# Masked cross-attention over 6404 context rows, then a gated expert feed-forward

A Trainium2 kernel in raw Bass, and a series of changes to it. Each change is traced through the code, then its result is given.

The sync queue loads `x`, the weights and the mask rows, and the scalar queue loads the context from tile 4 on in the four pieces of `CTX_CUTS`. The tensor engine turns the context up to four tiles at a time over 13 chunks into banks 0 and 1, while the scalar engine copies the chunks out and squares the projected keys for norm bounds. The vector engine folds the mask rows into per-tile flags, and a few small matmuls turn these into `plan`, the list and number of key tiles that the attention loops visit. If the bound on the scores is too large, an `If(general)` branch computes true row maxima; the feed-forward then runs 23 slot tiles with three staged weight buffers. Engines are ordered by hand-written semaphore counts.

## The inputs

The reference program's inputs, by name, type and shape:

~~~text
x: float32 [1, 1024, 128]
ctx_1024: float32 [1, 6404, 128]
mask_BxSxS2_bk1: bool [1, 1024, 6404]
L0_xattn_Wq: float32 [128, 128]
L0_xattn_bq: float32 [128]
L0_xattn_Wk: float32 [128, 128]
L0_xattn_bk: float32 [128]
L0_xattn_Wv: float32 [128, 128]
L0_xattn_bv: float32 [128]
L0_xattn_Wo: float32 [128, 128]
L0_xattn_bo: float32 [128]
L0_ffn_gate_w: float32 [8, 128]
L0_ffn_w1: float32 [512, 8, 128]
L0_ffn_b1: float32 [8, 512]
L0_ffn_w2: float32 [128, 8, 512]
L0_ffn_b2: float32 [8, 128]
~~~

## The kernel

This version passes the check below. Parts that the changes do not touch are left out, as marked.

~~~python
import concourse.bass as bass
from concourse import mybir
from contextlib import ExitStack
F32 = mybir.dt.float32
BF16 = mybir.dt.bfloat16
U8 = mybir.dt.uint8
U16 = mybir.dt.uint16
I32 = mybir.dt.int32
U32 = mybir.dt.uint32
ACT = mybir.ActivationFunctionType
ALU = mybir.AluOpType
AX = mybir.AxisListType
P = 128
S, D, H = 1024, 128, 16
HD = D // H
S2 = 6404
E, F = 8, 512
QT = S // P
FT = F // P
T = -(-S2 // P)
PAD = T * P - S2
KW = T * P
SCALE = float(HD) ** -0.5
BIG = 2.0 ** 100
EPS = 1e-5
MASK_CUTS = [(0, 36), (36, T)]
MASK_ROWS = [(0, 2)] + [(t, t + 1) for t in range(2, QT)]
GATE_STEPS = 13
XE = E + 1
PAIRS = 2 * S
NT = (PAIRS - E) // P + E
ROW = D + 2
XS_CUTS = [(0, 2), (2, 8), (8, 16), (16, NT)]
WST = 1032
COMBOS = [(0, 0), (1, 0), (2, 0), (0, 1), (1, 1), (0, 2), (1, 2)]
Q_RUNS = [(0, 3, 0), (3, 2, 1), (5, 2, 2)]
KEY_RUNS = [(8, 3), (32, 2), (48, 2)]
KEY_DMAS = 2 * len(KEY_RUNS)
G = H // 2
CHUNKS = -(-T // 4)
BF16_ONES = 1.0 + 0x3F80 / 2.0 ** 23
BOUND = 40.0
CTX_CUTS = [(4, 12), (12, 24), (24, 36), (36, T)]
ALL = 255.0 * P
def build(nc, x, ctx_in, mask, Wq, bq, Wk, bk, Wv, bv, Wo, bo, gate_w, w1, b1, w2, b2, out):
    with ExitStack() as es:
        def sb(name, shape, dt):
            return es.enter_context(nc.sbuf_tensor(name, shape, dt))
        def sem(name):
            return es.enter_context(nc.semaphore(name))
        kparts_dram = nc.dram_tensor("kparts_dram", (3, P, P), BF16, kind="Internal").ap()
        qparts_dram = nc.dram_tensor("qparts_dram", (len(COMBOS), P, S), BF16, kind="Internal").ap()
        xs_dram = nc.dram_tensor("xs_dram", (NT * P, ROW), F32, kind="Internal").ap()
        ys_dram = nc.dram_tensor("ys_dram", (PAIRS + 3 * P, D), F32, kind="Internal").ap()
# ... lines 55 to 187 left out
        slots_f = after[:, 1784:1800]
        oh_b = after[:, 1752:1784].bitcast(BF16)
        maskw = mask_u8[:, :, :].bitcast(I32)
        bank = es.enter_context(nc.psum_tensor("bank", [P, 8, 512], F32))
        maskT_ps = bank[:, 7, :].bitcast(BF16)
        b6 = bank[:, 6, :]
        pb = bank[:, 3, 256:512]
        sizes = bank[:, 4:6, :].rearrange("p a (t h) -> p (a t) h", h=H)
        names = ("x_in w_in row_in gate_in b1_in b2_in w1_in w2_in ctx_in ctxpad pad const ln sqrt xnT_ps xT_sb "
                 "q_ps q_sb qw qr qzero wt_ps wt_sb wtb_ps wtb_sb and_ cs_ps cs_sb pl_ps pl_sb plan_ready m_cb "
                 "m_kv m_kch m_kw m_kr m_mb m_qk m_red m_max m_fin m_finT m_finsb shift cb kv "
                 "kch kw kr vc mb mt mc vn acb ks_ps kp gen_ready qk ex pv ac u_ps u_dve cq_ps cq_sb at_ps x2s sqrt2 ln2 "
                 "gt gtexp gxr gmid rdy gT_ps gT_sb hps hact yps yacc b2ps outs vinit sp_at pool_at dve_at pe_at hs "
# ... lines 201 to 209 left out
        def _(sp):
            sp.dma_start(x_sb[:, :, :], x.rearrange("a (p t) d -> p (a t) d", t=QT)).then_inc(s["x_in"], 16)
            for i, w in enumerate((Wq, Wk, Wv, Wo)):
                sp.dma_start(wraw[:, i, :], w).then_inc(s["w_in"], 16)
            for i, b in enumerate((bq, bk, bv, bo)):
                sp.dma_start(brow[0:1, i, :], b.rearrange("(a n) -> a n", a=1)).then_inc(s["row_in"], 16)
            m = mask.rearrange("a (p t) k -> p (a t) k", t=QT)
            def mask_rows(b, j0, j1):
                c0, c1 = MASK_CUTS[b]
                k0 = max(c0 * P, PAD)
                for t0, t1 in MASK_ROWS[j0:j1]:
                    sp.dma_start(mask_u8[:, t0:t1, k0:c1 * P], m[:, t0:t1, k0 - PAD:c1 * P - PAD]).then_inc(mask_in[b][t1 - 1], 16)
            mask_rows(0, 0, 7)
            mask_rows(1, 0, 7)
            sp.wait_ge(s["q_sb"], 4)
            for c, reps, part in Q_RUNS:
                sp.dma_start(qparts_dram[c:c + reps].rearrange("c p q -> p c q"),
                             qparts[:, part:part + 1, :].broadcast_to([P, reps, S])).then_inc(s["qw"], 16)
            sp.wait_ge(s["qw"], 16 * len(Q_RUNS))
            for half in range(2):
                for w in range(2):
                    sp.dma_start(qS[64 * w + 8:64 * w + 64, 4 * half:4 * half + 4, :],
                                 qparts_dram.rearrange("c (d g w) q -> w (c d) g q", d=HD, w=2)[w, :, 4 * half:4 * half + 4]).then_inc(s["qr"], 16)
            def key_rows(i, first, chain, written, read, copied):
                sp.wait_ge(chain, i * 4 + 4)
                sp.dma_start(kparts_dram.rearrange("c p k -> p c k"), kparts[:, :, :]).then_inc(written, 16)
                sp.wait_ge(written, i * 16 + 16 - 16 * first)
                sp.sem_inc(s["sp_at"], 1)
                sp.wait_ge(copied, i + 1)
                sp.sem_inc(s["sp_at"], 1)
                for w in range(2):
                    for row, parts in KEY_RUNS:
                        sp.dma_start(keys_in[64 * w + row:64 * w + row + HD * parts, :, :],
                                     kparts_dram.rearrange("c (d g w) k -> w (c d) g k", d=HD, w=2)[w, 0:HD * parts]).then_inc(read, 16)
            sp.wait_ge(s["plan_ready"], 1)
            n = sp.value_load(plan[0:1, 64:65], min_val=1, max_val=T)
            sp.wait_ge(s["gen_ready"], 1)
# ... lines 247 to 258 left out
            with sp.Fori(1, n + 1) as i:
                key_rows(i, 1, s["kch"], s["kw"], s["kr"], s["kc"])
            sp.wait_ge(s["mb"], partial + 1)
            sp.sem_inc(s["sp_at"], 1)
            sp.dma_start(w1raw, w1.rearrange("(a p) e d -> p a e d", p=P)).then_inc(s["w1_in"], 16)
            sp.dma_start(w2raw, w2).then_inc(s["w2_in"], 16)
            sp.wait_ge(s["fill"], 2)
            for b in range(3):
                sp.dma_start(xs_dram.rearrange("(j s) c -> s j c", s=P)[:, b:NT:3, :],
                             fill[:, b:b + 1, :].broadcast_to([P, len(range(b, NT, 3)), ROW])).then_inc(s["xs_fill"], 16)
            sp.wait_ge(s["scat"], 16 * 2 * QT)
            for k, (j0, j1) in enumerate(XS_CUTS):
                sp.dma_start(xs_sb[:, j0:j1, :], xs_dram.rearrange("(j s) c -> s j c", s=P)[:, j0:j1, :]).then_inc(xs_in[k], 16)
            for b in range(3):
                sp.wait_ge(y_out[b], 16 * len(range(b, NT, 3)))
            sp.dma_start(back[0].rearrange("p (t d) -> p t d", d=D), ys_dram[0:S, :].rearrange("(p t) d -> p t d", t=QT)).then_inc(s["acc0"], 16)
            sp.dma_start(back[1].rearrange("p (t d) -> p t d", d=D), ys_dram[S:2 * S, :].rearrange("(p t) d -> p t d", t=QT)).then_inc(s["acc1"], 16)
# ... lines 276 to 348 left out
            def tile_in(place, cb, projected, before, values=False):
                tile = pool.value_load(place, min_val=0, max_val=T - 1)
                pool.wait_ge(projected, before)
                if values:
                    pool.wait_ge(s["vn"], before)
                    nc.gpsimd.tensor_copy(keep[:, :], flags[:, 0, bass.ds(tile, 1)]).then_inc(s["kp"], 1)
                    pool.wait_ge(s["kp"], 2 * before + 1)
                    nc.gpsimd.tensor_tensor(bvk[:, :], bv_all[:, :], keep[:, :].broadcast_to([P, D]), ALU.mult).then_inc(s["kp"], 1)
                nc.gpsimd.tensor_copy(cT[:, :], ctx_sb[:, bass.ds(tile, 1), :].rearrange("p a d -> p (a d)")).then_inc(cb, 1)
                return tile
            def mask_tile(i, tile):
                pool.wait_ge(s["m_qk"], i * 16 + 17)
                nc.gpsimd.tensor_copy(mbf[:, :, :], mask_u8[:, :, bass.ds(tile * P, P)]).then_inc(s["m_mb"], 1)
# ... lines 362 to 418 left out
        def layer_norm(dve, xin, xout, scratch, done, sqrt_done):
            c = [0]
            def step(ins):
                c[0] += 1
                ins.then_inc(done, 1)
                dve.wait_ge(done, c[0])
# ... lines 425 to 436 left out
            nc.vector.scalar_tensor_tensor(xout, xout, 2.0, col(inv), ALU.mult, ALU.mult).then_inc(done, 1)
            nc.vector.tensor_scalar(t1, t1, 0.5, None, ALU.mult).then_inc(done, 1)
        def parts3(dve, dst, src, res, chain, base):
            nc.vector.tensor_copy(dst[0], src).then_inc(chain, 1)
            dve.wait_ge(chain, base + 1)
            nc.vector.tensor_tensor(res[0], src, dst[0], ALU.subtract).then_inc(chain, 1)
            dve.wait_ge(chain, base + 2)
            nc.vector.tensor_copy(dst[1], res[0]).then_inc(chain, 1)
            dve.wait_ge(chain, base + 3)
            nc.vector.tensor_tensor(dst[2], res[0], dst[1], ALU.subtract).then_inc(chain, 1)
        @block.vector
        def _(dve):
            dve.wait_ge(s["x_in"], 16)
            layer_norm(dve, x_sb[:, :, :], xn, sq, s["ln"], s["sqrt"])
            dve.wait_ge(s["const"], 11)
            nc.vector.tensor_reduce(headsel[:, :], identb[:, :].rearrange("p (d h) -> p h d", d=HD), axis=AX.X, op=ALU.max).then_inc(s["hs"], 1)
            qp = bank[:, 2:4, :].rearrange("p a b -> p (a b)")
            at = {"and": 0}
            def ors(b, t0, t1):
                c0, c1 = MASK_CUTS[b]
                words = slice(c0 * P // 4, c1 * P // 4)
                for t in range(t0, t1):
                    dve.wait_ge(mask_in[b][t], 16)
                    if t > 1:
                        dve.wait_ge(s["and_"], at["and"])
                    nc.vector.scalar_tensor_tensor(and_acc[:, words], maskw[:, 0, words] if t == 1 else and_acc[:, words], 1, maskw[:, t, words],
                                                   ALU.logical_shift_left, ALU.bitwise_or).then_inc(s["and_"], 1)
                    at["and"] += 1
            def numbers(b):
                c0, c1 = MASK_CUTS[b]
                dve.wait_ge(s["and_"], at["and"])
                nc.vector.tensor_copy(bits[b], and_acc[:, :].bitcast(U8)[:, c0 * P:c1 * P]).then_inc(s["acb"], 1)
            def key_flags(b):
                c0, c1 = MASK_CUTS[b]
                sums = bank[:, 3, c0:c1]
                dve.wait_ge(s["ks_ps"], b + 1)
                nc.vector.tensor_scalar(flags[:, 0, c0:c1], sums, ALL - 0.5, None, ALU.is_lt).then_inc(s["pl_sb"], 1)
                nc.vector.tensor_scalar(flags[:, 2, c0:c1], sums, 0.5, None, ALU.is_gt).then_inc(s["pl_sb"], 1)
                dve.wait_ge(s["pl_sb"], 3 * b + 1)
                nc.vector.scalar_tensor_tensor(flags[:, 1, c0:c1], sums, 0.5, flags[:, 0, c0:c1], ALU.is_gt, ALU.mult).then_inc(s["pl_sb"], 1)
            dve.wait_ge(s["pad"], 1)
            ors(0, 1, 5)
# ... lines 479 to 481 left out
            ors(0, 5, QT)
            numbers(0)
            dve.wait_ge(s["qn_ps"], 1)
            nc.vector.tensor_reduce(nmax[:, 0, :], bank[:, 2, 0:P].rearrange("p (t h) -> p h t", h=H), axis=AX.X, op=ALU.max).then_inc(s["bd"], 1)
            nc.vector.tensor_copy(bv_all[:, :], bank[:, 2, P:2 * P]).then_inc(s["kb_sb"], 1)
            ors(1, 1, QT)
            key_flags(0)
            numbers(1)
            dve.wait_ge(s["kn_ps"], 8)
            nc.vector.tensor_reduce(nmax[:, 1, :], sizes[:, 0:32, :].rearrange("p t h -> p h t"), axis=AX.X, op=ALU.max).then_inc(s["bd"], 1)
            key_flags(1)
            dve.wait_ge(s["pl_ps"], 1)
            nc.vector.tensor_scalar(tcol[0:T, 0:2], pb[0:T, 0:2], 0.5, None, ALU.is_gt).then_inc(s["pl_sb"], 1)
            nc.vector.tensor_scalar(tcol[0:T, 3:4], pb[0:T, 2:3], 0.5, None, ALU.is_lt).then_inc(s["pl_sb"], 1)
            dve.wait_ge(s["pl_sb"], 8)
            nc.vector.tensor_tensor(tcol[0:T, 4:5], tcol[0:T, 0:1], tcol[0:T, 3:4], ALU.subtract).then_inc(s["pl_sb"], 1)
            dve.wait_ge(s["pl_sb"], 9)
            nc.vector.tensor_tensor(tcol[0:T, 2:3], tcol[0:T, 4:5], tcol[0:T, 1:2], ALU.subtract).then_inc(s["pl_sb"], 1)
            dve.wait_ge(s["pl_ps"], 2)
            nc.vector.tensor_tensor(tprod[0:T, 0:3], pb[0:T, 4:7], tcol[0:T, 1:4], ALU.mult).then_inc(s["pl_sb"], 1)
            dve.wait_ge(s["pl_sb"], 11)
            nc.vector.tensor_reduce(tprod[0:T, 3:4], tprod[0:T, 0:3], axis=AX.X, op=ALU.add).then_inc(s["pl_sb"], 1)
            dve.wait_ge(s["pl_sb"], 12)
            nc.vector.scalar_tensor_tensor(hot[0:T, :], iota_s[0:T, :], tprod[0:T, 3:4], tcol[0:T, 0:1].broadcast_to([T, 64]), ALU.is_equal, ALU.mult).then_inc(s["pl_sb"], 1)
            dve.wait_ge(s["kn_ps"], CHUNKS)
            nc.vector.tensor_reduce(nmax[:, 2, :], sizes[:, 32:T, :].rearrange("p t h -> p h t"), axis=AX.X, op=ALU.max).then_inc(s["bd"], 1)
            dve.wait_ge(s["pl_ps"], 3)
            nc.vector.tensor_scalar(plan[0:1, 64:65], pb[0:1, 8:9], 1.0, None, ALU.max)
            nc.vector.tensor_copy(plan[0:1, 0:64], pb[0:1, 64:128]).then_inc(s["plan_ready"], 1)
            dve.wait_ge(s["plan_ready"], 1)
            tile0 = dve.value_load(plan[0:1, 0:1], min_val=0, max_val=T - 1)
            dve.wait_ge(s["cc_sb"], CHUNKS)
            nc.vector.tensor_copy(cT[:, :], ctx_sb[:, bass.ds(tile0, 1), :].rearrange("p a d -> p (a d)")).then_inc(s["cb"], 1)
            nc.vector.tensor_copy(keep[:, :], flags[:, 0, bass.ds(tile0, 1)]).then_inc(s["kp"], 1)
            nc.vector.tensor_scalar(bound[:, 4:5], pb[0:1, 8:9], 0.5, None, ALU.is_lt).then_inc(s["pl_sb"], 1)
            nc.vector.tensor_copy(bound[:, 6:7], pb[0:1, 10:11])
            dve.wait_ge(s["pl_sb"], 14)
            nc.vector.tensor_tensor(bound[:, 4:5], bound[:, 4:5], pb[0:1, 9:10], ALU.add).then_inc(s["pl_sb"], 1)
            dve.wait_ge(s["kb_sb"], 1)
            dve.wait_ge(s["kp"], 1)
            nc.vector.tensor_scalar(bvk[:, :], bv_all[:, :], keep[:, :], None, ALU.mult).then_inc(s["kp"], 1)
            dve.wait_ge(s["bd_ps"], 1)
            nc.vector.tensor_reduce(norms[:, 0:1], bank[0:H, 2, P:2 * P], axis=AX.X, op=ALU.max).then_inc(s["bd"], 1)
            nc.vector.tensor_reduce(norms[:, 1:2], bank[0:H, 2, 2 * P:4 * P], axis=AX.X, op=ALU.max).then_inc(s["bd"], 1)
            dve.wait_ge(s["bd"], 5)
            nc.vector.tensor_tensor(norms[:, 2:3], norms[:, 0:1], norms[:, 1:2], ALU.mult).then_inc(s["bd"], 1)
            n = dve.value_load(plan[0:1, 64:65], min_val=1, max_val=T)
            def key_parts(i, kv, projected, kch):
                dve.wait_ge(kv, projected)
                kt = b6[:, P:2 * P]
                nc.vector.tensor_scalar(kparts[:, 0, :], kt, qk_col[:, 1:2], None, ALU.add).then_inc(kch, 1)
                dve.wait_ge(kch, i * 4 + 1)
                nc.vector.scalar_tensor_tensor(kres[:, 0, :], kt, qk_col[:, 1:2], kparts[:, 0, :], ALU.add, ALU.subtract).then_inc(kch, 1)
                dve.wait_ge(kch, i * 4 + 2)
                nc.vector.tensor_copy(kparts[:, 1, :], kres[:, 0, :]).then_inc(kch, 1)
                dve.wait_ge(kch, i * 4 + 3)
                nc.vector.tensor_tensor(kparts[:, 2, :], kres[:, 0, :], kparts[:, 1, :], ALU.subtract).then_inc(kch, 1)
            def key_copy(i, read, copied):
                dve.wait_ge(read, i * 16 * KEY_DMAS + 16 * KEY_DMAS)
                nc.vector.tensor_copy(keys[:, :, :].bitcast(F32), keys_in[:, :, :].bitcast(F32)).then_inc(copied, 1)
            def parts(i):
                dve.wait_ge(s["kp"], 2 * i + 2)
                key_parts(i, s["kv"], i + 1, s["kch"])
                nc.vector.tensor_copy(vnext[:, :, HD:HD + 1], keep[:, :].rearrange("p (h a) -> p h a", h=1).broadcast_to([P, H, 1]))
                nc.vector.scalar_tensor_tensor(vnext[:, :, 0:HD], b6[:, 2 * P:3 * P].rearrange("p (h d) -> p h d", d=HD), keep[:, :],
                                               bvk[:, :].rearrange("p (h d) -> p h d", d=HD), ALU.mult, ALU.add).then_inc(s["vn"], 1)
            parts(0)
            dve.wait_ge(s["bd_ps"], 2)
            nc.vector.tensor_reduce(bound[:, 0:1], bank[0:1, 3, P:P + H], axis=AX.X, op=ALU.max).then_inc(s["bd"], 1)
            dve.wait_ge(s["bd_sqrt"], 1)
            nc.vector.tensor_scalar(bound[:, 2:3], bound[:, 1:2], BOUND / SCALE, None, ALU.is_le).then_inc(s["bd"], 1)
            dve.wait_ge(s["bd"], 8)
            nc.vector.scalar_tensor_tensor(bound[:, 3:4], bound[:, 1:2], -1.0, bound[:, 2:3], ALU.mult, ALU.mult).then_inc(s["bd"], 1)
            nc.vector.tensor_scalar(bound[:, 5:6], bound[:, 2:3], -1.0, 1.0, ALU.mult, ALU.add).then_inc(s["bd"], 1)
            dve.wait_ge(s["bd"], 10)
            nc.vector.tensor_copy(plan[0:1, 65:66], bound[:, 5:6])
            dve.wait_ge(s["pl_sb"], 15)
            nc.vector.scalar_tensor_tensor(plan[0:1, 66:67], bound[:, 6:7], bound[:, 5:6], bound[:, 4:5], ALU.mult, ALU.add).then_inc(s["gen_ready"], 1)
            dve.wait_ge(s["mt"], 2)
            nc.vector.tensor_copy(maskT[:, 0, :], maskT_ps).then_inc(s["mc"], 1)
            dve.wait_ge(s["bd_row"], 1)
            dve.wait_ge(s["rowkey"], len(COMBOS) + 4)
            nc.vector.tensor_tensor(shift_col[:, :], bank[:, 3, 64:65], shift_rows[:, :], ALU.mult).then_inc(s["bias"], 1)
            dve.wait_ge(s["gen_ready"], 1)
            general = dve.value_load(plan[0:1, 65:66], min_val=0, max_val=1)
            with dve.If(general):
                nc.vector.memset(rmax[:, :, :, :], -4.0 * BIG).then_inc(s["m_max"], 1)
                dve.sem_inc(s["m_kc"], 1)
                dve.wait_ge(s["k0_ps"], 2)
                dve.sem_inc(s["m_red"], 2)
                def key_parts_max(i):
                    key_parts(i, s["m_kv"], i + 2, s["m_kch"])
                key_parts_max(0)
                dve.wait_ge(s["bias"], 3)
                key_copy(0, s["m_kr"], s["m_kc"])
                with dve.Fori(0, n) as i:
                    for u in range(16):
                        t, hh = u // 2, u % 2
                        dve.wait_ge(s["m_qk"], i * 16 + u + 18)
                        if u == 0:
                            dve.wait_ge(s["m_max"], i + 1)
                        nc.vector.tensor_reduce(tmax[:, :, 4 * hh:4 * hh + 4, t], bank[:, 2 * hh:2 * hh + 2, :].rearrange("p w (g k) -> p w g k", k=P),
                                                axis=AX.X, op=ALU.max).then_inc(s["m_red"], 1)
                        if u == 3:
                            dve.wait_ge(s["m_kw"], i * 16 + 16)
                            key_parts_max(i + 1)
                    dve.wait_ge(s["m_red"], i * 16 + 18)
                    nc.vector.tensor_tensor(rmax[:, :, :, :], rmax[:, :, :, :], tmax[:, :, :, :], ALU.max).then_inc(s["m_max"], 1)
                    key_copy(i + 1, s["m_kr"], s["m_kc"])
                dve.wait_ge(s["m_max"], n + 1)
                m2 = rmax[:, :, :, :].rearrange("p w g t -> p (w g t)")
                nc.vector.tensor_scalar(mres[:, 0, :], m2, -BIG / 4, -1.0, ALU.max, ALU.mult).then_inc(s["m_fin"], 1)
                dve.wait_ge(s["m_fin"], 1)
                parts3(dve, [mparts[:, k, :] for k in range(3)], mres[:, 0, :], [mres[:, 1, :]], s["m_fin"], 1)
# ... lines 596 to 603 left out
                dve.wait_ge(s["kones"], 1)
                dve.wait_ge(s["m_kw"], n * 16 + 16)
                dve.sem_inc(s["dve_at"], 1)
                dve.wait_ge(s["m_mb"], n)
                dve.sem_inc(s["dve_at"], 1)
            def mask_in_bf16(i):
                tile = dve.value_load(plan[0:1, bass.ds(i, 1)], min_val=0, max_val=T - 1)
                dve.wait_ge(s["mt"], i + 1)
                nc.vector.tensor_copy(mbf[:, :, :], mask_u8[:, :, bass.ds(tile * P, P)]).then_inc(s["mb"], 1)
            def mask_copy(i):
                dve.wait_ge(s["mt"], i + 2)
                nc.vector.tensor_copy(maskT[:, bass.ds(i % 2, 1), :], maskT_ps.rearrange("p (a q) -> p a q", a=1)).then_inc(s["mc"], 1)
            def value_copy():
                nc.vector.tensor_copy(vcur[:, :, 0:HD + 1], vnext[:, :, :]).then_inc(s["vc"], 1)
            def add(i, k):
                dve.wait_ge(s["pv"], i * 8 + k + 5)
                dve.wait_ge(s["ac"], i * 8 + k + 2)
                a = accU[:, k // 2, 512 * (k % 2):512 * (k % 2) + 512]
                nc.vector.tensor_tensor(a, bank[:, 4 + k % 2, :], a, ALU.add).then_inc(s["ac"], 1)
# ... lines 623 to 658 left out
            for hf in range(2):
                dve.wait_ge(s["u_ps"], hf + 1)
                U = bank[:, 4 * hf:4 * hf + 4, :].rearrange("p t (k c) -> p (t k) c", c=32)
# ... lines 662 to 686 left out
            def step(ins):
                c[0] += 1
                ins.then_inc(s["gt"], 1)
                dve.wait_ge(s["gt"], c[0])
            def root_step(ins):
                d[0] += 1
                ins.then_inc(s["sqrt2"], 1)
            def root_wait():
                dve.wait_ge(s["sqrt2"], d[0])
# ... lines 696 to 733 left out
            def slot_step(ins, k):
                ins.then_inc(s["slot"], 1)
                dve.wait_ge(s["slot"], k)
# ... lines 737 to 765 left out
            dve.wait_ge(s["tile_tab"], 3)
            nc.vector.tensor_scalar(tile_e_i, tile_e, float(E - 1), None, ALU.min).then_inc(s["tile_tab"], 1)
            for k in range(2):
                dve.wait_ge(s["gT_ps"], k + 1)
# ... lines 770 to 774 left out
            def slot_rows(j):
                dve.wait_ge(s["T_ps"], j + 1)
                if j >= 2:
                    dve.wait_ge(s["hps"], j - 1)
                nc.vector.tensor_copy(xsT[:, j % 2, :], bank[:, j % 2, 0:P]).then_inc(s["T_sb"], 1)
            def stage(j):
                e = dve.value_load(tile_e_i[0:1, j:j + 1], min_val=0, max_val=E - 1)
                if j >= 3:
                    dve.wait_ge(s["yps"], j - 2)
                nc.vector.tensor_copy(wst[:, j % 3, 0:512], w1T[:, bass.ds(e, 1), :, :].rearrange("p x a f -> p (x a f)"))
                nc.vector.tensor_copy(wst[:, j % 3, 1024:1024 + FT], b1T[:, bass.ds(e, 1), :].rearrange("p x a -> p (x a)"))
                nc.vector.tensor_copy(wst[:, j % 3, 512:1024], w2T[:, bass.ds(e, 1), :, :].rearrange("p x a d -> p (x a d)")).then_inc(s["stg"], 1)
            def gated(j):
                dve.wait_ge(s["yps"], j + 1)
                if j >= 3:
                    dve.wait_ge(y_out[j % 3], 16 * (j // 3))
                nc.vector.tensor_scalar(ysb[:, j % 3, :], bank[:, 4 + j % 2, 0:P], xs_sb[:, j, D:D + 1], None, ALU.mult).then_inc(s["yacc"], 1)
            stage(0)
            stage(1)
# ... lines 794 to 800 left out
            for k in range(2):
                dve.wait_ge(s["acc0" if k == 0 else "acc1"], 16)
                if k == 1:
                    dve.wait_ge(s["fin"], 1)
                nc.vector.tensor_tensor(x2, x2, back[k].rearrange("p (t d) -> p t d", d=D), ALU.add).then_inc(s["fin"], 1)
        @block.scalar
        def _(act):
            def context(k):
                t0, t1 = CTX_CUTS[k]
                whole = t1 - t1 % 4
                act.dma_start(ctx_sb[:, t0:whole, :].rearrange("p (c j) d -> p c (j d)", j=4),
                             ctx_in[0, t0 * P - PAD:whole * P - PAD, :].rearrange("(c p j) d -> p c (j d)", p=P, j=4)).then_inc(ctx_in_s[k], 16)
                if whole < t1:
                    act.dma_start(ctx_sb[:, whole:t1, :].rearrange("p j d -> p (j d)"),
                                 ctx_in[0, whole * P - PAD:S2, :].rearrange("(p j) d -> p (j d)", j=t1 - whole)).then_inc(ctx_in_s[k], 16)
            for k in range(len(CTX_CUTS)):
                context(k)
            nc.scalar.preload_act_table(ACT.Sqrt)
            act.wait_ge(s["gate_in"], 16)
            nc.scalar.activation(gate_c, gate_raw, ACT.Copy, scale=-1.0 / D, accum_out=gate_mid[:, :]).then_inc(s["gmid"], 1)
            act.wait_ge(s["gmid"], 1)
            nc.scalar.activation(gate_c, gate_raw, ACT.Identity, bias=gate_mid[:, :]).then_inc(s["gmid"], 1)
            act.wait_ge(s["row_in"], 64)
            for row, flat in ((0, bq_turned), (1, bk_turned)):
                nc.scalar.activation(flat[:, :].rearrange("p (d h) -> p h d", h=H), brow[0:1, row, :].rearrange("p (h d) -> p h d", d=HD), ACT.Copy).then_inc(s["qk_rows"], 1)
            act.wait_ge(s["wt_ps"], 1)
            nc.scalar.activation(wT[:, 0:4, :], bank[:, 4, :].rearrange("p (a b) -> p a b", a=4), ACT.Copy).then_inc(s["wt_sb"], 1)
            act.wait_ge(s["wt_sb"], 1)
            for which, turn in ((1, wk_turned), (0, wq_turned)):
                nc.scalar.activation(turn[:, :].rearrange("p (d h) -> p h d", h=H), wT[:, which, :].rearrange("p (h d) -> p h d", d=HD), ACT.Copy).then_inc(s["wk_sb"], 1)
            act.wait_ge(s["qk_ps"], 1)
            nc.scalar.activation(qk_col[:, :], bank[:, 6, 0:3], ACT.Copy).then_inc(s["qk_sb"], 1)
            act.wait_ge(s["wt_ps"], 2)
            nc.scalar.activation(gateT[:, 0:E], bank[:, 5, 0:E], ACT.Copy).then_inc(s["wt_sb"], 1)
            act.wait_ge(s["ln"], 5)
            nc.scalar.activation(stat[:, 2, :], stat[:, 1, :], ACT.Sqrt).then_inc(s["sqrt"], 1)
            nc.scalar.activation(b1T[:, :, :].rearrange("p e a -> p a e"), bank[:, 5, 64:64 + FT * E].rearrange("p (a e) -> p a e", a=FT), ACT.Copy).then_inc(s["wt_sb"], 1)
            act.wait_ge(s["qk_sb"], 1)
            act.wait_ge(s["const"], 3)
            nc.scalar.activation(bo_cols, ones[:, 0:P], ACT.Copy, scale=qk_col[:, 2:3]).then_inc(s["gmid"], 1)
            for k in range(2):
                act.wait_ge(s["xnT_ps"], k + 1)
                nc.scalar.activation(xT[:, 512 * k:512 * k + 512], bank[:, 2 + k, :], ACT.Copy).then_inc(s["xT_sb"], 1)
            for c in range(CHUNKS + 1):
                if c == 2:
                    act.wait_ge(s["qk_ps"], 2)
                    nc.scalar.activation(ext[:, 0:2 * XE + QT * E], bank[:, 7, 0:2 * XE + QT * E], ACT.Copy).then_inc(s["qk_sb"], 1)
                if c == 1:
                    act.wait_ge(s["q_ps"], 1)
# ... lines 850 to 854 left out
                if c < CHUNKS:
                    w = min(512, KW - 512 * c)
                    act.wait_ge(s["cc_ps"], c + 1)
                    nc.scalar.activation(ctxT[:, 512 * c:512 * c + w].rearrange("p (k j) -> p k j", k=P), bank[:, c % 2, 0:w].rearrange("p (j k) -> p k j", k=P),
                                         ACT.Copy, accum_out=csums[:, c:c + 1]).then_inc(s["cc_sb"], 1)
                if c >= 1:
                    w = min(512, KW - 512 * (c - 1))
                    act.wait_ge(s["kk_ps"], c)
                    if c >= 3:
                        act.wait_ge(s["kn_ps"], c - 2)
                    nc.scalar.activation(squares[:, (c - 1) % 2, 0:w], bank[:, 6 + (c - 1) % 2, 0:w], ACT.Square, bias=qk_col[:, 1:2]).then_inc(s["sqr"], 1)
            act.wait_ge(s["qw"], 16 * len(Q_RUNS))
            act.wait_ge(s["qn_ps"], 1)
            nc.scalar.activation(arenaA[:, :].rearrange("p (a b) -> p a b", b=512), ones[:, :].rearrange("p (a b) -> p a b", a=1).broadcast_to([P, 8, 512]), ACT.Copy, scale=0.0).then_inc(s["ac"], 1)
            act.wait_ge(s["bd"], 7)
            nc.scalar.activation(bound[:, 1:2], bound[:, 0:1], ACT.Sqrt, scale=1.02).then_inc(s["bd_sqrt"], 1)
            nc.scalar.preload_act_table(ACT.Exp)
            act.wait_ge(s["plan_ready"], 1)
            n = act.value_load(plan[0:1, 64:65], min_val=1, max_val=T)
            act.wait_ge(s["bias"], 1)
            act.wait_ge(s["kzero"], 2)
            nc.scalar.activation(keys_in[64:65, :, :].rearrange("p g k -> p (g k)"), shift_col[64:65, :].broadcast_to([1, G * P]), ACT.Copy).then_inc(s["bias"], 1)
            act.wait_ge(s["kc"], 1)
            for hf in range(2):
# ... lines 879 to 888 left out
            for hf in range(2):
                act.wait_ge(s["cq_ps"], hf + 1)
                nc.scalar.activation(ctxqT[:, 512 * hf:512 * hf + 512], bank[:, hf, :], ACT.Copy).then_inc(s["cq_sb"], 1)
            for t in range(QT):
                act.wait_ge(s["x2s"], 2 * (t // 4) + 2)
# ... lines 894 to 900 left out
            for k in range(16):
# ... lines 902 to 907 left out
                dst = w1T[:, k % 8, :, :] if k < 8 else w2T[:, k - 8, :, :]
                nc.scalar.activation(dst, bank[:, 4 + k % 4, :].rearrange("p (a b) -> p a b", a=FT), ACT.Copy).then_inc(s["wtb_sb"], 1)
            nc.scalar.preload_act_table(ACT.Gelu_apprx_tanh)
            for j in range(NT):
# ... lines 912 to 919 left out
        def _(pe):
# ... lines 921 to 935 left out
            mm(b6[:, 0:1], bq_turned[:, :], ones[0:1, 0:1], start=True, stop=True)
            mm(b6[:, 1:2], bk_turned[:, :], ones[0:1, 0:1], start=True, stop=True).then_inc(s["qk_ps"], 1)
            def normed_turn():
                pe.wait_ge(s["ln"], 10)
                for t in range(QT):
                    last = nc.tensor.transpose(bank[:, 2 + t // 4, (t % 4) * P:(t % 4 + 1) * P], xn[:, t, :], ident[:, :])
                    if t % 4 == 3:
                        last.then_inc(s["xnT_ps"], 1)
            def queries():
                pe.wait_ge(s["wk_sb"], 2)
                pe.wait_ge(s["xT_sb"], 2)
                for k in range(2):
                    last = mm(bank[:, 2 + k, :], wq_turned[:, :], xT[:, 512 * k:512 * k + 512], start=True, stop=True)
                last.then_inc(s["q_ps"], 1)
            def query_norms():
                pe.wait_ge(s["hs"], 1)
                pe.wait_ge(s["qsqr"], 2)
                for t in range(QT):
                    mm(bank[:, 2, t * H:(t + 1) * H], q_squares[:, t // 4, t % 4 * P:(t % 4 + 1) * P], headsel[:, :], start=True, stop=True)
                mm(bank[:, 2, P:2 * P], ones[0:1, 0:P], brow[0:1, 2, :], start=True, stop=True).then_inc(s["qn_ps"], 1)
            def key_sums(b):
                pe.wait_ge(s["acb"], b + 1)
                pe.wait_ge(s["const"], 12)
                pe.wait_ge(s["qsqr"], 2)
                c0, c1 = MASK_CUTS[b]
                for t in range(c0, c1):
                    last = mm(bank[:, 3, t:t + 1], bits[b][:, (t - c0) * P:(t - c0 + 1) * P], onesb[:, 0:1], start=True, stop=True)
                last.then_inc(s["ks_ps"], 1)
            def plan_counts():
                pe.wait_ge(s["pl_sb"], 6)
                for a in range(3):
                    last = mm(pb[0:T, a:a + 1], flags[:, a, :], onesb[:, 0:1], start=True, stop=True)
                last.then_inc(s["pl_ps"], 1)
            def plan_places():
                pe.wait_ge(s["pl_sb"], 10)
                pe.wait_ge(s["const"], 14)
                mm(pb[0:T, 4:7], trib[0:T, 0:T], tcol[0:T, 1:4], start=True, stop=False)
                mm(pb[0:T, 5:6], onesb[0:T, 0:T], tcol[0:T, 1:2], start=False, stop=False)
                mm(pb[0:T, 6:7], onesb[0:T, 0:T], tcol[0:T, 4:5], start=False, stop=True).then_inc(s["pl_ps"], 1)
            def plan_list():
                pe.wait_ge(s["pl_sb"], 13)
                mm(pb[0:1, 64:128], iota_pb[0:T, :], hot[0:T, :], start=True, stop=True)
                mm(pb[0:1, 8:11], onesb[0:T, 0:1], tcol[0:T, 0:3], start=True, stop=True).then_inc(s["pl_ps"], 1)
            cuts = {t0: k for k, (t0, _) in enumerate(CTX_CUTS)}
            def context_turn(c):
                if c >= 2:
                    pe.wait_ge(s["cc_sb"], c - 1)
                for t in range(4 * c, min(4 * c + 4, T)):
                    if t in cuts:
                        pe.wait_ge(ctx_in_s[cuts[t]], 32 if cuts[t] == len(CTX_CUTS) - 1 else 16)
                    last = nc.tensor.transpose(bank[:, c % 2, (t - 4 * c) * P:(t - 4 * c + 1) * P], ctx_sb[:, t, :], ident[:, :])
                last.then_inc(s["cc_ps"], 1)
            normed_turn()
            pe.wait_ge(s["ctx_in"], 16)
            context_turn(0)
            queries()
# ... lines 992 to 1001 left out
            for c in range(1, CHUNKS + 2):
                if c == 7:
                    query_norms()
                if c == 2:
                    pe.wait_ge(s["qk_sb"], 2)
                if c == 10:
                    key_sums(0)
                if c == 12:
                    key_sums(1)
                if c == 13:
                    plan_counts()
                if c == 14:
                    plan_places()
                if c < CHUNKS:
                    context_turn(c)
# ... lines 1017 to 1028 left out
            plan_list()
            pe.wait_ge(s["bd"], 3)
            for a in range(3):
                last = nc.tensor.transpose(bank[0:H, 2, (a + 1) * P:(a + 2) * P], nmax[:, a, :], ident[:, :])
            last.then_inc(s["bd_ps"], 1)
            def mask_turn(i):
                pe.wait_ge(s["mb"], i + 1)
                for t in range(QT):
                    last = nc.tensor.transpose(maskT_ps[:, t * P:(t + 1) * P], mbf[:, t, :], identb[:, :])
                last.then_inc(s["mt"], 1)
            def project_keys(i, cb):
                pe.wait_ge(cb, i + 1)
                return mm(b6[:, P:2 * P], wk_turned[:, :], cT[:, :], start=True, stop=True)
            def project_values():
                return mm(b6[:, 2 * P:3 * P], cT[:, :], wT[:, 2, :], start=True, stop=True)
            def project(i, cb, kv, values):
                last = project_keys(i, cb)
                if values:
                    last = project_values()
                last.then_inc(kv, 1)
            project(0, s["cb"], s["kv"], True)
            pe.wait_ge(s["bd"], 6)
            mm(bank[0:1, 3, P:P + H], norms[:, 2:3], ident[0:H, 0:H], start=True, stop=True).then_inc(s["bd_ps"], 1)
            def first_keys(g0, g1):
                for gg in range(g0, g1):
                    for part in range(3):
                        at = (part * G + gg) * P
                        last = mm(bank[:, 4 + gg // 4, gg % 4 * P:(gg % 4 + 1) * P], pick[:, at:at + P], kparts[:, part, :], start=(part == 0), stop=(part == 2))
                last.then_inc(s["k0_ps"], 1)
            pe.wait_ge(s["kch"], 4)
            pe.wait_ge(s["pick"], 1)
            pe.sem_inc(s["mt"], 1)
            first_keys(0, 4)
            mask_turn(0)
            pe.wait_ge(s["bd"], 9)
            mm(bank[:, 3, 64:65], ones[0:1, 0:P], bound[0:1, 3:4], start=True, stop=True).then_inc(s["bd_row"], 1)
            first_keys(4, G)
            pe.wait_ge(s["gen_ready"], 1)
# ... lines 1067 to 1069 left out
            with pe.If(general):
                pe.wait_ge(s["mc"], 1)
                pe.wait_ge(s["vn"], 1)
                pe.wait_ge(s["qr"], 64)
# ... lines 1074 to 1106 left out
            def hide(u, tile):
                kk = u // 2
                cols = slice(512 * (kk % 2), 512 * (kk % 2) + 512)
                for a in range(2):
                    mm(bank[:, 2 * (u % 2) + a, :], nbig[:, :], maskT[:, bass.ds(tile % 2, 1), cols].rearrange("p a q -> p (a q)"), start=True, stop=False)
            def products(u, hides):
                kk = u // 2
                g, cols = 2 * (kk // 2) + u % 2, slice(512 * (kk % 2), 512 * (kk % 2) + 512)
                for a in range(2):
                    rows = slice(64 * a, 64 * a + 64)
                    last = mm(bank[:, 2 * (u % 2) + a, :], keys[rows, g, :], qS[rows, g, cols], start=not hides, stop=True, tile_position=(64 * a, 0))
                last.then_inc(s["qk"], 1)
            def scores(i, u, ui, tile, hides):
                pe.wait_ge(s["ex"], i * 16 + ui + 1)
                if hides:
                    hide(u, tile)
                products(u, hides)
# ... lines 1124 to 1173 left out
            def sums_turn(half):
                for t in range(4 * half, 4 * half + 4):
                    for gg in range(4):
                        last = nc.tensor.transpose(bank[:, t, gg * P:(gg + 1) * P], accU[:, gg, t * P:(t + 1) * P], ident[:, :])
                last.then_inc(s["u_ps"], 1)
# ... lines 1179 to 1182 left out
            def expert_weights(k0, k1):
                pe.wait_ge(s["w1_in" if k0 < E else "w2_in"], 16)
                for k in range(k0, k1):
                    if k >= 4:
                        pe.wait_ge(s["wtb_sb"], k - 3)
                    for a in range(FT):
                        src = w1raw[:, a, k, :] if k < E else w2raw[:, k - E, a * P:(a + 1) * P]
                        last = nc.tensor.transpose(bank[:, 4 + k % 4, a * P:(a + 1) * P], src, ident[:, :])
                    last.then_inc(s["wtb_ps"], 1)
# ... lines 1192 to 1226 left out
            def slots_turn(j):
                if j in first:
                    pe.wait_ge(xs_in[first[j]], 16)
                if j >= 2:
                    pe.wait_ge(s["T_sb"], j - 1)
                nc.tensor.transpose(bank[:, j % 2, 0:P], xs_sb[:, j, 0:D], ident[:, :]).then_inc(s["T_ps"], 1)
            def up(j):
                pe.wait_ge(s["T_sb"], j + 1)
                pe.wait_ge(s["stg"], j + 1)
                if j >= 2:
                    pe.wait_ge(s["hact"], j - 1)
                for a in range(FT):
                    last = mm(bank[:, 2 + j % 2, a * P:(a + 1) * P], wst[:, j % 3, a * P:(a + 1) * P], xsT[:, j % 2, :], start=True, stop=True)
                last.then_inc(s["hps"], 1)
            def down(j):
                pe.wait_ge(s["hact"], j + 1)
                if j >= 2:
                    pe.wait_ge(s["yacc"], j)
                for a in range(FT):
                    last = mm(bank[:, 4 + j % 2, 0:P], hT[:, j % 2, a, :], wst[:, j % 3, 512 + a * P:512 + (a + 1) * P],
                              start=(a == 0), stop=(a == FT - 1))
                last.then_inc(s["yps"], 1)
# ... lines 1249 to 1257 left out
_INS = ['x', 'ctx_1024', 'mask_BxSxS2_bk1', 'L0_xattn_Wq', 'L0_xattn_bq', 'L0_xattn_Wk', 'L0_xattn_bk', 'L0_xattn_Wv',
        'L0_xattn_bv', 'L0_xattn_Wo', 'L0_xattn_bo', 'L0_ffn_gate_w', 'L0_ffn_w1', 'L0_ffn_b1', 'L0_ffn_w2', 'L0_ffn_b2']
def kernel(**inputs):
# ... lines 1261 to 1266 left out
    for name in _INS:
        a = _np.ascontiguousarray(inputs[name])
        arrays[f"in_{name}_dram"] = a
        args.append(nc.dram_tensor(f"in_{name}_dram", a.shape, _mybir.dt.from_np(a.dtype), kind="ExternalInput").ap())
    args.append(nc.dram_tensor("out_0_dram", (1, S, D), F32, kind="ExternalOutput").ap())
# ... lines 1272 to 1275 left out
~~~

## The check

Each version is built for the chip and then run in the instruction-level simulator with its race detector on. The run must end, and the outputs must be finite and agree with the reference within bounds. A version can fail by a data race (a PSUM bank conflict among them), a semaphore race, a deadlock, NaN or inf, wrong values, a read of memory that it has not written, or a refusal by the build. The simulator fills memory that was never written with NaN and refuses most reads of bytes that still belong to an earlier tile.

## Change 1, to the kernel above

~~~diff
--- before.py
+++ after.py
@@ -214,12 +214,27 @@
             for i, b in enumerate((bq, bk, bv, bo)):
                 sp.dma_start(brow[0:1, i, :], b.rearrange("(a n) -> a n", a=1)).then_inc(s["row_in"], 16)
             m = mask.rearrange("a (p t) k -> p (a t) k", t=QT)
+            def context(k):
+                t0, t1 = CTX_CUTS[k]
+                whole = t1 - t1 % 4
+                sp.dma_start(ctx_sb[:, t0:whole, :].rearrange("p (c j) d -> p c (j d)", j=4),
+                             ctx_in[0, t0 * P - PAD:whole * P - PAD, :].rearrange("(c p j) d -> p c (j d)", p=P, j=4)).then_inc(ctx_in_s[k], 16)
+                if whole < t1:
+                    sp.dma_start(ctx_sb[:, whole:t1, :].rearrange("p j d -> p (j d)"),
+                                 ctx_in[0, whole * P - PAD:S2, :].rearrange("(p j) d -> p (j d)", j=t1 - whole)).then_inc(ctx_in_s[k], 16)
             def mask_rows(b, j0, j1):
                 c0, c1 = MASK_CUTS[b]
                 k0 = max(c0 * P, PAD)
                 for t0, t1 in MASK_ROWS[j0:j1]:
                     sp.dma_start(mask_u8[:, t0:t1, k0:c1 * P], m[:, t0:t1, k0 - PAD:c1 * P - PAD]).then_inc(mask_in[b][t1 - 1], 16)
-            mask_rows(0, 0, 7)
+            context(0)
+            mask_rows(0, 0, 1)
+            context(1)
+            mask_rows(0, 1, 3)
+            context(2)
+            mask_rows(0, 3, 5)
+            context(3)
+            mask_rows(0, 5, 7)
             mask_rows(1, 0, 7)
             sp.wait_ge(s["q_sb"], 4)
             for c, reps, part in Q_RUNS:
@@ -805,16 +820,6 @@
                 nc.vector.tensor_tensor(x2, x2, back[k].rearrange("p (t d) -> p t d", d=D), ALU.add).then_inc(s["fin"], 1)
         @block.scalar
         def _(act):
-            def context(k):
-                t0, t1 = CTX_CUTS[k]
-                whole = t1 - t1 % 4
-                act.dma_start(ctx_sb[:, t0:whole, :].rearrange("p (c j) d -> p c (j d)", j=4),
-                             ctx_in[0, t0 * P - PAD:whole * P - PAD, :].rearrange("(c p j) d -> p c (j d)", p=P, j=4)).then_inc(ctx_in_s[k], 16)
-                if whole < t1:
-                    act.dma_start(ctx_sb[:, whole:t1, :].rearrange("p j d -> p (j d)"),
-                                 ctx_in[0, whole * P - PAD:S2, :].rearrange("(p j) d -> p (j d)", j=t1 - whole)).then_inc(ctx_in_s[k], 16)
-            for k in range(len(CTX_CUTS)):
-                context(k)
             nc.scalar.preload_act_table(ACT.Sqrt)
             act.wait_ge(s["gate_in"], 16)
             nc.scalar.activation(gate_c, gate_raw, ACT.Copy, scale=-1.0 / D, accum_out=gate_mid[:, :]).then_inc(s["gmid"], 1)
~~~

The change moves `context(k)` from the scalar queue to the sync queue and makes its four calls each ahead of one of four groups of block 0 `mask_rows` loads. Two things are to be checked: whether the split `mask_rows(0, ...)` calls cover every entry of `MASK_ROWS` once, so that each `mask_in` semaphore reaches 16, and whether each `ctx_in_s[k]` still reaches the count that `context_turn` awaits before reading `ctx_sb`.

`MASK_ROWS` holds seven entries: `(0, 2)`, then `(2, 3)` to `(7, 8)`. The four new calls for block 0 slice it as `MASK_ROWS[j0:j1]` and take entries 0, 1 to 2, 3 to 4 and 5 to 6. Each entry adds 16 to `mask_in[0][t1 - 1]`, for indices 1 to 7. The `ors(0, ...)` calls await `mask_in[b][t]` at 16 for those same indices, so every wait has exactly one load.

The first three entries of `CTX_CUTS` end at 12, 24 and 36. There `whole < t1` is false, and one load brings `ctx_in_s[k]` to 16. The last ends at 51, so `whole` is 48 and two loads bring `ctx_in_s[3]` to 32. `context_turn` awaits 16, 16, 16 and 32, which are the full counts, so all bytes of a cut have landed before its first transpose.

The loads stand ahead of `sp.wait_ge(s["q_sb"], 4)`, the first wait in the sync block, so no tensor engine work can hold them back.

Verdict: it passes the check.

Result: the version passed the check.

## Change 2, to the kernel above

~~~diff
--- before.py
+++ after.py
@@ -869,7 +869,6 @@
             act.wait_ge(s["bd"], 7)
             nc.scalar.activation(bound[:, 1:2], bound[:, 0:1], ACT.Sqrt, scale=1.02).then_inc(s["bd_sqrt"], 1)
             nc.scalar.preload_act_table(ACT.Exp)
-            act.wait_ge(s["plan_ready"], 1)
             n = act.value_load(plan[0:1, 64:65], min_val=1, max_val=T)
             act.wait_ge(s["bias"], 1)
             act.wait_ge(s["kzero"], 2)
@@ -1055,6 +1054,7 @@
                         at = (part * G + gg) * P
                         last = mm(bank[:, 4 + gg // 4, gg % 4 * P:(gg % 4 + 1) * P], pick[:, at:at + P], kparts[:, part, :], start=(part == 0), stop=(part == 2))
                 last.then_inc(s["k0_ps"], 1)
+            n = pe.value_load(plan[0:1, 64:65], min_val=1, max_val=T)
             pe.wait_ge(s["kch"], 4)
             pe.wait_ge(s["pick"], 1)
             pe.sem_inc(s["mt"], 1)
~~~

The change drops the scalar engine's wait on `plan_ready` before it loads `n` from `plan`, and adds a load of the same word on the tensor engine after `first_keys` is defined. Two things are to be checked: whether the wait on `bd` at 7 orders the scalar load after the write of `plan[0:1, 64:65]`, and whether the tensor engine's earlier waits order its load likewise.

The write of `plan[0:1, 64:65]` stands directly ahead of the copy that raises `plan_ready`, and the vector engine then runs `dve.wait_ge(s["plan_ready"], 1)` itself. Three raises of `bd` precede that wait, from the reductions into `nmax`. Raises 4 and 5 fill `norms[:, 0:1]` and `norms[:, 1:2]`, raise 6 is their product, and raise 7 is the reduction into `bound[:, 0:1]`; all four follow the wait. The Trainium skill, on its page "PSUM — Partial Sum Buffer", says that the vector queue is strict FIFO and that an increment on an engine instruction fires at completion. A count of 7 therefore implies `plan_ready` at 1, and `act.wait_ge(s["bd"], 7)` precedes the scalar load.

On the tensor engine, `pe.wait_ge(s["bd"], 6)` stands ahead of the new load, and raise 6 also follows the vector engine's wait on `plan_ready`. The load adds no wait of its own. The later writes to `plan` go to columns 65 and 66, so both engines read the finished word.

Verdict: it passes the check.

Result: the version passed the check.

## Change 3, on top of change 1

~~~diff
--- before.py
+++ after.py
@@ -191,7 +191,6 @@
         bank = es.enter_context(nc.psum_tensor("bank", [P, 8, 512], F32))
         maskT_ps = bank[:, 7, :].bitcast(BF16)
         b6 = bank[:, 6, :]
-        pb = bank[:, 3, 256:512]
         sizes = bank[:, 4:6, :].rearrange("p a (t h) -> p (a t) h", h=H)
         names = ("x_in w_in row_in gate_in b1_in b2_in w1_in w2_in ctx_in ctxpad pad const ln sqrt xnT_ps xT_sb "
                  "q_ps q_sb qw qr qzero wt_ps wt_sb wtb_ps wtb_sb and_ cs_ps cs_sb pl_ps pl_sb plan_ready m_cb "
@@ -500,20 +499,20 @@
             nc.vector.tensor_reduce(nmax[:, 0, :], bank[:, 2, 0:P].rearrange("p (t h) -> p h t", h=H), axis=AX.X, op=ALU.max).then_inc(s["bd"], 1)
             nc.vector.tensor_copy(bv_all[:, :], bank[:, 2, P:2 * P]).then_inc(s["kb_sb"], 1)
             ors(1, 1, QT)
-            key_flags(0)
             numbers(1)
             dve.wait_ge(s["kn_ps"], 8)
             nc.vector.tensor_reduce(nmax[:, 1, :], sizes[:, 0:32, :].rearrange("p t h -> p h t"), axis=AX.X, op=ALU.max).then_inc(s["bd"], 1)
+            key_flags(0)
             key_flags(1)
             dve.wait_ge(s["pl_ps"], 1)
-            nc.vector.tensor_scalar(tcol[0:T, 0:2], pb[0:T, 0:2], 0.5, None, ALU.is_gt).then_inc(s["pl_sb"], 1)
-            nc.vector.tensor_scalar(tcol[0:T, 3:4], pb[0:T, 2:3], 0.5, None, ALU.is_lt).then_inc(s["pl_sb"], 1)
+            nc.vector.tensor_scalar(tcol[0:T, 0:2], b6[0:T, 0:2], 0.5, None, ALU.is_gt).then_inc(s["pl_sb"], 1)
+            nc.vector.tensor_scalar(tcol[0:T, 3:4], b6[0:T, 2:3], 0.5, None, ALU.is_lt).then_inc(s["pl_sb"], 1)
             dve.wait_ge(s["pl_sb"], 8)
             nc.vector.tensor_tensor(tcol[0:T, 4:5], tcol[0:T, 0:1], tcol[0:T, 3:4], ALU.subtract).then_inc(s["pl_sb"], 1)
             dve.wait_ge(s["pl_sb"], 9)
             nc.vector.tensor_tensor(tcol[0:T, 2:3], tcol[0:T, 4:5], tcol[0:T, 1:2], ALU.subtract).then_inc(s["pl_sb"], 1)
             dve.wait_ge(s["pl_ps"], 2)
-            nc.vector.tensor_tensor(tprod[0:T, 0:3], pb[0:T, 4:7], tcol[0:T, 1:4], ALU.mult).then_inc(s["pl_sb"], 1)
+            nc.vector.tensor_tensor(tprod[0:T, 0:3], b6[0:T, 4:7], tcol[0:T, 1:4], ALU.mult).then_inc(s["pl_sb"], 1)
             dve.wait_ge(s["pl_sb"], 11)
             nc.vector.tensor_reduce(tprod[0:T, 3:4], tprod[0:T, 0:3], axis=AX.X, op=ALU.add).then_inc(s["pl_sb"], 1)
             dve.wait_ge(s["pl_sb"], 12)
@@ -521,17 +520,17 @@
             dve.wait_ge(s["kn_ps"], CHUNKS)
             nc.vector.tensor_reduce(nmax[:, 2, :], sizes[:, 32:T, :].rearrange("p t h -> p h t"), axis=AX.X, op=ALU.max).then_inc(s["bd"], 1)
             dve.wait_ge(s["pl_ps"], 3)
-            nc.vector.tensor_scalar(plan[0:1, 64:65], pb[0:1, 8:9], 1.0, None, ALU.max)
-            nc.vector.tensor_copy(plan[0:1, 0:64], pb[0:1, 64:128]).then_inc(s["plan_ready"], 1)
+            nc.vector.tensor_scalar(plan[0:1, 64:65], b6[0:1, 8:9], 1.0, None, ALU.max)
+            nc.vector.tensor_copy(plan[0:1, 0:64], b6[0:1, 64:128]).then_inc(s["plan_ready"], 1)
             dve.wait_ge(s["plan_ready"], 1)
             tile0 = dve.value_load(plan[0:1, 0:1], min_val=0, max_val=T - 1)
             dve.wait_ge(s["cc_sb"], CHUNKS)
             nc.vector.tensor_copy(cT[:, :], ctx_sb[:, bass.ds(tile0, 1), :].rearrange("p a d -> p (a d)")).then_inc(s["cb"], 1)
             nc.vector.tensor_copy(keep[:, :], flags[:, 0, bass.ds(tile0, 1)]).then_inc(s["kp"], 1)
-            nc.vector.tensor_scalar(bound[:, 4:5], pb[0:1, 8:9], 0.5, None, ALU.is_lt).then_inc(s["pl_sb"], 1)
-            nc.vector.tensor_copy(bound[:, 6:7], pb[0:1, 10:11])
+            nc.vector.tensor_scalar(bound[:, 4:5], b6[0:1, 8:9], 0.5, None, ALU.is_lt).then_inc(s["pl_sb"], 1)
+            nc.vector.tensor_copy(bound[:, 6:7], b6[0:1, 10:11])
             dve.wait_ge(s["pl_sb"], 14)
-            nc.vector.tensor_tensor(bound[:, 4:5], bound[:, 4:5], pb[0:1, 9:10], ALU.add).then_inc(s["pl_sb"], 1)
+            nc.vector.tensor_tensor(bound[:, 4:5], bound[:, 4:5], b6[0:1, 9:10], ALU.add).then_inc(s["pl_sb"], 1)
             dve.wait_ge(s["kb_sb"], 1)
             dve.wait_ge(s["kp"], 1)
             nc.vector.tensor_scalar(bvk[:, :], bv_all[:, :], keep[:, :], None, ALU.mult).then_inc(s["kp"], 1)
@@ -969,25 +968,25 @@
             def plan_counts():
                 pe.wait_ge(s["pl_sb"], 6)
                 for a in range(3):
-                    last = mm(pb[0:T, a:a + 1], flags[:, a, :], onesb[:, 0:1], start=True, stop=True)
+                    last = mm(b6[0:T, a:a + 1], flags[:, a, :], onesb[:, 0:1], start=True, stop=True)
                 last.then_inc(s["pl_ps"], 1)
             def plan_places():
                 pe.wait_ge(s["pl_sb"], 10)
                 pe.wait_ge(s["const"], 14)
-                mm(pb[0:T, 4:7], trib[0:T, 0:T], tcol[0:T, 1:4], start=True, stop=False)
-                mm(pb[0:T, 5:6], onesb[0:T, 0:T], tcol[0:T, 1:2], start=False, stop=False)
-                mm(pb[0:T, 6:7], onesb[0:T, 0:T], tcol[0:T, 4:5], start=False, stop=True).then_inc(s["pl_ps"], 1)
+                mm(b6[0:T, 4:7], trib[0:T, 0:T], tcol[0:T, 1:4], start=True, stop=False)
+                mm(b6[0:T, 5:6], onesb[0:T, 0:T], tcol[0:T, 1:2], start=False, stop=False)
+                mm(b6[0:T, 6:7], onesb[0:T, 0:T], tcol[0:T, 4:5], start=False, stop=True).then_inc(s["pl_ps"], 1)
             def plan_list():
                 pe.wait_ge(s["pl_sb"], 13)
-                mm(pb[0:1, 64:128], iota_pb[0:T, :], hot[0:T, :], start=True, stop=True)
-                mm(pb[0:1, 8:11], onesb[0:T, 0:1], tcol[0:T, 0:3], start=True, stop=True).then_inc(s["pl_ps"], 1)
+                mm(b6[0:1, 64:128], iota_pb[0:T, :], hot[0:T, :], start=True, stop=True)
+                mm(b6[0:1, 8:11], onesb[0:T, 0:1], tcol[0:T, 0:3], start=True, stop=True).then_inc(s["pl_ps"], 1)
             cuts = {t0: k for k, (t0, _) in enumerate(CTX_CUTS)}
             def context_turn(c):
                 if c >= 2:
                     pe.wait_ge(s["cc_sb"], c - 1)
                 for t in range(4 * c, min(4 * c + 4, T)):
                     if t in cuts:
-                        pe.wait_ge(ctx_in_s[cuts[t]], 32 if cuts[t] == len(CTX_CUTS) - 1 else 16)
+                        pe.wait_ge(ctx_in_s[cuts[t]], 16)
                     last = nc.tensor.transpose(bank[:, c % 2, (t - 4 * c) * P:(t - 4 * c + 1) * P], ctx_sb[:, t, :], ident[:, :])
                 last.then_inc(s["cc_ps"], 1)
             normed_turn()
~~~

The change moves the plan results from `pb` in bank 3 to `b6`, calls `key_flags(0)` just before `key_flags(1)`, and makes `context_turn` wait for 16 on every `ctx_in_s`. Two things are to be checked: whether a count of 16 on the last `ctx_in_s` means all its tiles have landed in `ctx_sb`, and whether no other bank 6 access overlaps the plan results' lifetime.

The last cut is `(36, T)` with `T` equal to 51, so `whole` is 48 and `context(3)` issues two loads on `ctx_in_s[3]`: tiles 36 to 47, then tiles 48 to 50. Each adds 16, and nothing separates them on the sync queue. `context_turn` waits on `ctx_in_s` only where `t in cuts`, so this semaphore is awaited there once, at tile 36 in `context_turn(9)`, now for 16 of the final 32.

The Trainium skill's page "DMA: Bandwidth & Descriptors" says that engines finish independently and that a second transfer's early completions can fill a count meant for the first. The 16 can thus come from either load. Even if it came wholly from the first, `context_turn(12)` transposes tiles 48 to 50 with no further wait on `ctx_in_s[3]`. This semaphore race could let a chip read stale tiles as well.

In bank 6, `plan_counts` at `c == 13` now writes columns 0 to 2, inside the columns 0 to 383 that the scalar engine squares at its own `c` of 13. The tensor engine meets `context_turn(9)` four steps earlier, so the ambiguous wait comes first.

Verdict: it fails with a semaphore race.

Result: the version failed with a semaphore race.

~~~text
SemaphoreRace: PE (I-2699) waits for semaphore $234 ctx_in3 >= 16, which can be met by SP (I-69) (incremented it to 16) and also by SP (I-70) (incremented it to 32): on hardware the wait may pass after either.
~~~
